# A change to a kernel

A Trainium2 kernel in raw Bass. Each change is traced through the code before it is run; then its result is given, and at the end why.

## The inputs

From the reference program:

~~~python
kernel_name = 'mk_conv_seq_d4_conv_nhwc384_r4_611aa4'
~~~

The reference program's inputs, by name, type and shape:

~~~text
x: float32 [4, 32, 32, 96]
L0_conv_sin: float32 [32, 32, 8]
L0_conv_cos: float32 [32, 32, 8]
L0_conv_mask: float32 [12, 1024, 1024]
L0_conv_pos_w: float32 [3, 3, 1, 96]
L0_conv_pos_b: float32 [96]
L0_conv_ln1_g: float32 [96]
L0_conv_ln1_b: float32 [96]
L0_conv_q_w: float32 [96, 96]
L0_conv_q_b: float32 [96]
L0_conv_k_w: float32 [96, 96]
L0_conv_k_b: float32 [96]
L0_conv_v_w: float32 [96, 96]
L0_conv_v_b: float32 [96]
L0_conv_lepe_w: float32 [5, 5, 1, 96]
L0_conv_lepe_b: float32 [96]
L0_conv_out_w: float32 [96, 96]
L0_conv_out_b: float32 [96]
L0_conv_ln2_g: float32 [96]
L0_conv_ln2_b: float32 [96]
L0_conv_fc1_w: float32 [96, 384]
L0_conv_fc1_b: float32 [384]
L0_conv_fc2_w: float32 [384, 96]
L0_conv_fc2_b: float32 [96]
L0_conv_dw_w: float32 [3, 3, 1, 384]
L0_conv_dw_b: float32 [384]
L1_conv_ln_g: float32 [96]
L1_conv_ln_b: float32 [96]
L1_conv_w_in: float32 [384, 96]
L1_conv_w_out: float32 [96, 192]
L1_conv_f_wih_fw: float32 [288, 192]
L1_conv_f_whh_fw: float32 [288, 96]
L1_conv_f_bih_fw: float32 [288]
L1_conv_f_bhh_fw: float32 [288]
L1_conv_f_wih_rv: float32 [288, 192]
L1_conv_f_whh_rv: float32 [288, 96]
L1_conv_f_bih_rv: float32 [288]
L1_conv_f_bhh_rv: float32 [288]
L1_conv_b_wih_fw: float32 [288, 192]
L1_conv_b_whh_fw: float32 [288, 96]
L1_conv_b_bih_fw: float32 [288]
L1_conv_b_bhh_fw: float32 [288]
L1_conv_b_wih_rv: float32 [288, 192]
L1_conv_b_whh_rv: float32 [288, 96]
L1_conv_b_bih_rv: float32 [288]
L1_conv_b_bhh_rv: float32 [288]
L2_conv_n1_g: float32 [96]
L2_conv_n1_b: float32 [96]
L2_conv_w_in: float32 [96, 192]
L2_conv_b_in: float32 [192]
L2_conv_k_conv: float32 [3, 3, 1, 192]
L2_conv_on_g: float32 [192]
L2_conv_on_b: float32 [192]
L2_conv_w_out: float32 [192, 96]
L2_conv_b_out: float32 [96]
L2_conv_n2_g: float32 [96]
L2_conv_n2_b: float32 [96]
L2_conv_w1: float32 [96, 384]
L2_conv_b1: float32 [384]
L2_conv_w2: float32 [384, 96]
L2_conv_b2: float32 [96]
L3_conv_n1_g: float32 [96]
L3_conv_n1_b: float32 [96]
L3_conv_w_in: float32 [96, 192]
L3_conv_b_in: float32 [192]
L3_conv_k_conv: float32 [3, 3, 1, 192]
L3_conv_on_g: float32 [192]
L3_conv_on_b: float32 [192]
L3_conv_w_out: float32 [192, 96]
L3_conv_b_out: float32 [96]
L3_conv_n2_g: float32 [96]
L3_conv_n2_b: float32 [96]
L3_conv_w1: float32 [96, 384]
L3_conv_b1: float32 [384]
L3_conv_w2: float32 [384, 96]
L3_conv_b2: float32 [96]
~~~

## The kernel

This version passes the check below. Parts that the changes do not touch are left out, as marked.

~~~python
import concourse.bass as bass
from concourse import mybir
from concourse.alu_op_type import AluOpType as ALU
from contextlib import ExitStack, contextmanager
F = mybir.dt.float32
BF = mybir.dt.bfloat16
H16 = mybir.dt.float16
ACT = mybir.ActivationFunctionType
AX = mybir.AxisListType
NB = 4
HH = 32
L = HH * HH
N = NB * L
C = 96
# ... lines 15 to 18 left out
BANK = 512
def cols(b):
    return slice(b * L, (b + 1) * L)
# ... lines 22 to 47 left out
def border(padded, width):
    _, _, rows, columns = padded.shape
    inner = slice(width, rows - width)
    return [padded[:, :, 0:width, :], padded[:, :, rows - width:rows, :],
            padded[:, :, inner, 0:width], padded[:, :, inner, columns - width:columns]]
def layernorm(nc, tag, src, dst, gain, bias, means, eps, beside=None, extra=None):
    average, collect, spread = means
    blocks = L // 128
    with ExitStack() as ctx:
# ... lines 57 to 61 left out
        parts = [sb(f"parts{i}", [128, 128], BF) for i in range(2)]
        mean = [ctx.enter_context(nc.psum_tensor(f"{tag}_mean{i}", [C, L], F)) for i in range(2)]
        factor = ctx.enter_context(nc.psum_tensor(f"{tag}_factor", [C, L], F))
        factor = [factor, mean[0], mean[1], factor]
        var = ctx.enter_context(nc.psum_tensor(f"{tag}_var", [128, BANK], F))
        mean_ok, centered, squared, var_ok, rooted, inverted, split, spread_ok, scaled = map(
# ... lines 68 to 75 left out
        def _(pe):
# ... lines 77 to 91 left out
            def spread_out(b):
# ... lines 93 to 97 left out
                for j in range(blocks):
                    mm = pe.matmul(factor[b][:, j * 128:(j + 1) * 128], spread[:, j, 0:C], parts[b % 2][:, :],
                                   start=(j % 4 == 0), stop=True, skip_group_check=True)
# ... lines 101 to 118 left out
        def _(ve):
# ... lines 120 to 122 left out
            def invert(b):
                inv, to = inverse[b % 2], parts[b % 2]
# ... lines 125 to 127 left out
                ve.tensor_scalar(to[:, :], inv[:, :], 1.0, None, ALU.mult).then_inc(split, 1)
                ve.wait_ge(split, 4 * b + 1)
                ve.tensor_tensor(inv[64:128, :], inv[64:128, :], to[64:128, :], ALU.subtract).then_inc(split, 1)
                ve.wait_ge(split, 4 * b + 2)
                ve.tensor_scalar(to[64:128, :], inv[64:128, :], 1.0, None, ALU.mult).then_inc(split, 1)
                ve.wait_ge(split, 4 * b + 3)
                ve.tensor_tensor(to[96:128, :], inv[96:128, :], to[96:128, :], ALU.subtract).then_inc(split, 1)
            def scale(b):
# ... lines 136 to 144 left out
            scale(0)
            invert(2)
            scale(1)
            invert(3)
            scale(2)
            if extra:
                extra.add_folded(ve)
            scale(3)
# ... lines 153 to 182 left out
def project(nc, tag, sources, weight, tiles, rows, finish, engine, beside=None):
    ring = 4
    with ExitStack() as ctx:
        product = [ctx.enter_context(nc.psum_tensor(f"{tag}_product{k}", [128, L], F)) for k in range(ring)]
# ... lines 187 to 211 left out
def depthwise(nc, tag, jobs, size, on_tensor, batch=tuple(range(NB)), ident=None, beside=None):
    work = [(k, b, half) for k in range(len(jobs)) for b in batch for half in range(2)]
    own, shared = work[:len(work) - on_tensor], work[len(work) - on_tensor:]
# ... lines 215 to 217 left out
    with ExitStack() as ctx:
        sem = lambda name: ctx.enter_context(semaphore(nc, f"{tag}_{name}"))
        tap_done, ident_ok, diag_ok, summed, taken = map(sem, ("tap_done", "ident", "diag", "summed", "taken"))
# ... lines 221 to 224 left out
        out_ps = [ctx.enter_context(nc.psum_tensor(f"{tag}_sum{i}", [P, BANK], F)) for i in range(8)]
        block = ctx.enter_context(nc.Block())
        HALF = HH // 2
        part = lambda t, b, rows: t[:, cols(b)].rearrange("p (y x) -> p y x", y=HH)[:, 0:rows]
# ... lines 229 to 238 left out
        def _(act):
            if not made:
                act.wait_ge(ident_ok, 2)
            for k in diag_jobs:
                for tap in range(T_):
                    act.activation(diag[k][:, tap, :], ident[:, :], ACT.Identity,
                                   scale=jobs[k][1][:, tap:tap + 1]).then_inc(diag_ok, 1)
# ... lines 246 to 269 left out
        def _(ve):
            done = 0
            for k in range(len(jobs)):
                padded, taps, bias, addend, out = jobs[k]
                images = [(b, HALF * sum((k, b, half) in own for half in range(2))) for b in batch]
                images = [(b, rows) for b, rows in images if rows]
                for tap in range(T_):
                    dy, dx = tap // size, tap % size
                    for b, rows in images:
                        window = padded[:, b, dy:dy + rows, dx:dx + HH]
                        dst = part(out, b, rows)
# ... lines 281 to 284 left out
                        elif tap == 0:
                            ve.scalar_tensor_tensor(dst, window, taps[:, 0:1], part(addend, b, rows), ALU.mult,
# ... lines 287 to 292 left out
                if bias is not None and addend is not None:
                    for b, rows in images:
                        ve.wait_ge(tap_done, done - len(images) + 1)
                        dst = part(out, b, rows)
# ... lines 297 to 300 left out
NG = 3
T = 16
NC = L // T
GC = 2 * NB
# ... lines 305 to 307 left out
def gate_tiles(nc, ctx):
    sb = lambda n, shape, dt=F: ctx.enter_context(nc.sbuf_tensor("g_" + n, shape, dt, side="right"))
    return dict(w_out=sb("w_out", [C, 2, C]), w_in=sb("w_in", [C, 4 * C]),
                wi=sb("wi", [C + 2, 2, 2, ND * NG, 128], H16), wp=sb("wp", [C + 1, 2, ND * NG, 128], H16),
                unscale=sb("unscale", [C, 2]), of_x=sb("of_x", [C + 2, 1], mybir.dt.int32))
def gate_loads(nc, ctx, d, gates):
    raw = lambda n, rows: ctx.enter_context(nc.sbuf_tensor("g_" + n, [rows, ND * NG, C], F))
    gates.update(wih=[raw(f"wih{k}", GATE_ROWS[k]) for k in range(2)], whh=raw("whh", C + 1),
                 loaded=ctx.enter_context(semaphore(nc, "g_loaded")))
    return [(gates["wih"][0][:, :, :], d["L1_wih"][0:C]), (gates["wih"][1][:, :, :], d["L1_wih"][C:2 * C + 2]),
            (gates["whh"][:, :, :], d["L1_whh"]), (gates["w_in"][:, :], d["L1_w_in"]),
            (gates["w_out"][:, :, :], d["L1_w_out"].rearrange("(s p) c -> p s c", p=C))]
GATE_LOADS = 5
def down_and_gates(nc, tag, x, h, w, gates):
# ... lines 322 to 324 left out
    wi, wp, unscale, of_x, wih, whh, w_in = (gates[n] for n in ("wi", "wp", "unscale", "of_x", "wih", "whh", "w_in"))
    recycle(nc)
    with ExitStack() as c:
        tmp = lambda n, s, dt=F: c.enter_context(nc.sbuf_tensor("g_" + n, s, dt))
        sem = lambda n: c.enter_context(semaphore(nc, f"g_{n}"))
        magnitude = [tmp(f"magnitude{k}", [C + 2, ND * NG, C]) for k in range(2)]
# ... lines 331 to 336 left out
        scale, negated = tmp("scale", [C + 2, 1], I32), tmp("negated", [C + 2, 1])
        of_wih, of_wih_negated = tmp("of_wih", [C + 2, 1]), tmp("of_wih_negated", [C + 2, 1])
        ring = 3
        product = [c.enter_context(nc.psum_tensor(f"{tag}_product{k}", [C, L], F)) for k in range(ring)]
        in_rows, small = (c.enter_context(nc.psum_tensor(f"g_{n}", s, F))
# ... lines 342 to 344 left out
        ident_ok, absolute, magnitude_read, reached, bounded, reduced, turned, picked, sent, high = map(
            sem, ("ident_ok", "absolute", "magnitude_read", "reached", "bounded", "reduced", "turned", "picked", "sent",
                  "high"))
        guarded, floored, widest, divided, scaled_by, whh_scaled, wih_scaled, part0 = map(
# ... lines 349 to 352 left out
        def _(po):
# ... lines 354 to 360 left out
            po.memset(wp[:, :, :, C:128], 0.0)
        @block.scalar
        def _(act):
            act.wait_ge(gates["loaded"], 16 * GATE_LOADS)
            act.activation(gain_size[:, :], gates["gain"][:, :], ACT.Abs).then_inc(absolute, 1)
            act.activation(offset_size[:, :], gates["offset"][:, :], ACT.Abs).then_inc(absolute, 1)
# ... lines 367 to 372 left out
            act.activation(wp[:, 0, :, 0:C], whole, ACT.Copy).then_inc(high, 1)
# ... lines 374 to 377 left out
        def _(pe):
            for b in range(NB):
                if b >= ring:
                    pe.wait_ge(taken, b - ring + 1)
                for k in range(2):
# ... lines 383 to 388 left out
                    if b == 0 and k == 0:
                        pe.wait_ge(reached, 1)
                        for m in range(2):
                            mm = pe.matmul(bound[:, m:m + 1], w_in_size[:, m * C:(m + 1) * C], reach[:, :],
                                           start=(m == 0), stop=True, skip_group_check=True)
# ... lines 394 to 404 left out
        def _(ve):
# ... lines 406 to 442 left out
            ve.tensor_scalar(scale[:, :], divisor[:, :].bitcast(I32), -1.0, (254 + 14) * E23, ALU.mult,
# ... lines 444 to 447 left out
            by = scale[:, :].bitcast(F)
# ... lines 449 to 452 left out
                                    ALU.mult).then_inc(scaled_by, 1)
            ve.wait_ge(scaled_by, 4)
            of_gate = lambda t: t.rearrange("p (d g) c -> p d g c", g=NG)
            keep_way, update = of_gate(whole), of_gate(whole)[:, :, 1, :]
            ve.tensor_scalar(keep_way[:, :, 0, :], keep_way[:, :, 0, :], by[0:C + 1], None, ALU.mult)
            ve.tensor_scalar(keep_way[:, :, 2, :], keep_way[:, :, 2, :], by[0:C + 1], None, ALU.mult)
            ve.tensor_scalar(update, update, negated[0:C + 1, :], None, ALU.mult).then_inc(whh_scaled, 1)
            for k in range(2):
                of = of_gate(wih[k][:, :, :])
                for g, factor in ((0, of_wih), (1, of_wih_negated), (2, of_wih)):
                    op = ve.tensor_scalar(of[:, :, g, :], of[:, :, g, :], factor[0:K[k], :], None, ALU.mult)
                op.then_inc(wih_scaled, 1)
            add(1)
            ve.wait_ge(high, 1)
            ve.tensor_tensor(wp[:, 1, :, 0:C], whole, wp[:, 0, :, 0:C], ALU.subtract)
            add(2)
            for k in range(2):
                ve.wait_ge(part0, k + 1)
                ve.tensor_tensor(wi[0:K[k], k, 1, :, 0:C], wih[k][:, :, :], wi[0:K[k], k, 0, :, 0:C], ALU.subtract)
            add(3)
def gru_phase(nc, inner, Y, wi, wp, unscale, ema):
    with ExitStack() as c:
        def sb(n, s, d=F): return c.enter_context(nc.sbuf_tensor("g_" + n, s, d))
        def sem(n): return c.enter_context(semaphore(nc, "g_" + n))
        hp = [sb(f"hp{u}", [97, GC, 2], H16) for u in range(2)]
# ... lines 478 to 493 stand in the diff
                   for uk, t in n_bank.items()}
        column = lambda u, t: t if u == 0 else T - 1 - t
        def projections(pe, chunk, items):
            k = chunk % 2
# ... lines 498 to 507 stand in the diff
        @block.tensor
        def _(pe):
            pe.wait_ge(init, 4)
            projections(pe, 0, items)
            for s in range(L):
                chunk, t = divmod(s, T)
# ... lines 514 to 540 stand in the diff
                ve.memset(gates[u][:, :, :], 0.0).then_inc(init, 1)
                ve.wait_ge(init, 2 * u + 1)
                ve.memset(gates[u][:, :, 2:3], 1.0)
                ve.memset(hp[u][0:96, :, :], 0.0)
                ve.memset(hp[u][96:97, :, 1], 1.0)
                ve.memset(hp[u][96:97, :, 0], 0.0)
                ve.memset(hs[u][:, :, :, :], 0.0).then_inc(init, 1)
            ve.wait_ge(init, 4)
# ... lines 549 to 564 stand in the diff
                ve.wait_ge(n_and_zh[u], 2 * s + 2)
                keep = flat(gates[u][:, :, 0:6:3])
                ve.tensor_tensor_scan(flat(hp[u][0:C]), keep, flat(e1[u][:, :, :]), 0.0, ALU.mult,
                                      ALU.subtract).then_inc(h1_ok[u], 1)
                ve.tensor_tensor_scan(flat(hs[u][:, t % 2]), keep, flat(e1[u][:, :, :]), 0.0, ALU.mult,
                                      ALU.subtract).then_inc(h_ok[u], 1)
            def low_part(u, t, s):
                ve.wait_ge(h_ok[u], s + 1)
                ve.tensor_tensor(hp[u][0:C, :, 0], hs[u][:, t % 2, :, 1], hp[u][0:C, :, 1],
                                 ALU.subtract).then_inc(h2_ok[u], 1)
            for s in range(L):
                chunk, t = divmod(s, T)
                k = chunk % 2
                before_n(0, k, t, s)
                z_times_h(0, t, s)
                new_h(0, t, s)
                before_n(1, k, t, s)
                low_part(0, t, s)
                z_times_h(1, t, s)
                new_h(1, t, s)
                low_part(1, t, s)
        @block.scalar
        def _(act):
            to_gate, to_tanh = act.alloc_register("g_to_gate"), act.alloc_register("g_to_tanh")
            act.reg_load(to_gate, unscale[0:1, 0:1].bitcast(mybir.dt.int32))
            act.reg_load(to_tanh, unscale[0:1, 1:2].bitcast(mybir.dt.int32))
            act.preload_act_table(ACT.Sigmoid)
            for s in range(L):
# ... lines 593 to 602 stand in the diff
        @block.gpsimd
        def _(po):
            yv = Y[:, :, :].rearrange("p d (b t) -> p d b t", b=NB)
            for s in range(L):
                for u in range(2):
                    po.wait_ge(h_ok[u], s + 1)
                    if u:
                        po.sem_inc(seen, 1)
                    h = hs[u][:, s % 2, :, 1].rearrange("p (d b) -> p d b", d=2)
# ... lines 612 to 622 stand in the diff
LAG = 2
BESIDE = (0, 1, 2, 3)
OTHER_TAPS = [tap for tap in range(25) if tap != 12]
def attention(nc, mask, first_masks, first_mask_in, q_rows, k_rows, v_tokens, o_parts, first_parts, first_parts_in,
              vpad, lepe, lepe_w):
    with ExitStack() as ctx:
        sb = lambda name, shape, dt=F: ctx.enter_context(nc.sbuf_tensor("a_" + name, shape, dt))
        sem = lambda name: ctx.enter_context(semaphore(nc, "a_" + name))
        masks = [first_masks, [sb(f"mask1{c}", [128, L]) for c in range(4)]]
        qs = [sb(f"q{i}", [KR, BANK], BF) for i in range(2)]
        ks = [sb(f"k{i}", [KR, L], BF) for i in range(2)]
        vs = [sb(f"v{i}", [128, 8, 32]) for i in range(2)]
        negated = [sb(f"negated{i}", [128, L]) for i in range(4)]
        negmax = [sb(f"negmax{i}", [128, 1]) for i in range(4)]
        probs = [sb(f"probs{i}", [128, L]) for i in range(2)]
        probs_t = [sb(f"probs_t{i}", [128, 8, BANK]) for i in range(2)]
        o_sb = [sb(f"o_sb{i}", [128, BANK]) for i in range(2)]
        ident = sb("ident", [128, 128])
        term = sb("term", [C, HH, HH])
        convolved = sem("convolved")
        scores = [ctx.enter_context(nc.psum_tensor(f"a_scores{i}", [128, L], F)) for i in range(2)]
        turned = [ctx.enter_context(nc.psum_tensor(f"a_turned{i}", [128, 4, 128], F)) for i in range(3)]
        o_ps = ctx.enter_context(nc.psum_tensor("a_o", [128, BANK], F))
        def turned_bank(half, m):
            return turned[m % 2] if half == 0 else turned[2]
        qk_in = [sem(f"qk_in{i}") for i in range(2)]
# ... lines 649 to 665 left out
        def _(sp):
            def body(h, first, last):
                for half in range(2):
                    for b in range(NB):
                        p = b % 2
                        g = h * GROUPS_PER_HEAD + half * NB + b
                        if not (first and half == 0 and b < 2):
                            sp.wait_ge(scored, 4 * (g - 1))
                        one = slice(h, h + 1) if isinstance(h, int) else bass.ds(h, 1)
                        k = k_rows[b, one].rearrange("o c j t -> (o c j) t")
                        q = q_rows[b, one, :, :, half * BANK:(half + 1) * BANK].rearrange("o i c t -> (o i c) t")
                        sp.dma_start(ks[p][:, :], k.unsqueeze(0).broadcast_to([3, 3 * HD, L])
                                     ).then_inc(qk_in[p], 16)
                        sp.dma_start(qs[p][:, :], q.unsqueeze(1).broadcast_to([3 * HD, 3, BANK])
                                     ).then_inc(qk_in[p], 16)
                        if not (first and half == 0 and b < 3):
# ... lines 682 to 684 left out
                            gone = one if (b == 3 or half == 1) else (slice(h - 1, h) if isinstance(h, int)
# ... lines 686 to 705 left out
        def _(po):
# ... lines 707 to 725 left out
            def body(h, first, last):
                for half in range(2):
                    for b in range(NB):
                        g = h * GROUPS_PER_HEAD + half * NB + b
                        if not (first and half == 0 and b < 2):
# ... lines 731 to 733 left out
                        po.sem_inc(v_may, 1)
                        po.wait_ge(convolved, done(g))
                        po.tensor_copy(vs[b % 2][:, :, 0:8], head).then_inc(v_ok, 1)
                        if b == 1 and not (last and half == 1):
                            mask_load(h if half == 0 else h + 1, 1 - half, not (half == 0 and first))
# ... lines 739 to 754 left out
        def _(pe):
# ... lines 756 to 768 left out
            def values(g, p, part, guard):
                if part == 0:
# ... lines 771 to 773 left out
                if guard and part == 0:
                    pe.wait_ge(o_taken, g)
                for j in range(4):
                    kt = 4 * part + j
                    mm = pe.matmul(o_ps[32 * j:32 * j + 32, :], vs[p][:, kt, :], probs_t[p][:, kt, :],
                                   start=(part == 0), stop=(part == 1), tile_position=(0, 32 * j))
                if part == 1:
# ... lines 781 to 791 left out
            def body(h, first, last):
                for m, gi, c in chunk_steps():
                    n = h * CHUNKS_PER_HEAD + m
                    g = h * GROUPS_PER_HEAD + gi
                    if first and m == 0:
                        score(0, 0, 0, 0, 0, False)
                    if not (last and m == CHUNKS_PER_HEAD - 1):
                        ga = gi + (c == 3)
                        score(n + 1, (c + 1) % 4, ga % 2, h * GROUPS_PER_HEAD + ga, m + 1, not (first and m < 1))
                    if not (first and m == 0):
                        turn(n - 1, (m - 1) % CHUNKS_PER_HEAD, first and m < 3, first and m < 2)
                    if c == 2 and not (first and gi == 0):
                        values(g - 1, (gi - 1) % 2, 0, not (first and gi < 2))
                    if c == 0 and not (first and gi < 2):
# ... lines 806 to 812 left out
        def copy_turned(eng, half, n, m, g, gi, first):
            eng.wait_ge(turned_ok[half], n + 1)
            if m % 4 == 0 and not (first and gi < 2):
# ... lines 816 to 823 left out
        def _(ve):
            def body(h, first, last):
                for m, gi, c in chunk_steps():
# ... lines 827 to 832 left out
                    if not (first and m < 4):
                        ve.wait_ge(expd, n - 3)
                    ve.sem_inc(max_may, 1)
                    ve.tensor_tensor_reduce(out=negated[m % 4][:, :], in0=scores[m % 2][:, :],
                                            in1=masks[half][c][:, :], scale=-1.0, scalar=3.0e38, op0=ALU.add,
                                            op1=ALU.min, accum_out=negmax[m % 4][:, :]).then_inc(maxed, 1)
                    if not (first and m < LAG):
                        copy_turned(ve, 0, n - LAG, (m - LAG) % CHUNKS_PER_HEAD,
                                    h * GROUPS_PER_HEAD + (m - LAG) // 4, ((m - LAG) // 4) % GROUPS_PER_HEAD, first)
# ... lines 842 to 846 left out
        def _(act):
# ... lines 848 to 852 left out
            def body(h, first, last):
                for m, gi, c in chunk_steps():
# ... lines 855 to 857 left out
                    if not (first and m < 2):
                        act.wait_ge(turned_ok[1], n - 1)
                    act.activation(probs[m % 2][:, :], negated[m % 4][:, :], ACT.Exp, bias=negmax[m % 4][:, :],
                                   scale=-1.0).then_inc(expd, 1)
                    if not (first and m == 0):
                        copy_turned(act, 1, n - 1, (m - 1) % 32, h * GROUPS_PER_HEAD + (m - 1) // 4,
                                    ((m - 1) // 4) % GROUPS_PER_HEAD, first)
                    if c == 1 and not (first and gi < 2):
                        take_o(g - 2, (gi - 2) % GROUPS_PER_HEAD, not (first and gi < 4))
# ... lines 867 to 871 left out
def bass_program(nc, d):
    RETIRED.clear()
    q_rows = nc.dram_tensor("q_rows", [NB, NH, 3, HD, L], BF, kind="Internal").ap()
    k_rows = nc.dram_tensor("k_rows", [NB, NH, HD, 3, L], BF, kind="Internal").ap()
    o_parts = nc.dram_tensor("o_parts", [NH, 2, NB, 4, 9, BANK], F, kind="Internal").ap()
    with ExitStack() as ctx:
        x = ctx.enter_context(nc.sbuf_tensor("x", [C, N], F))
        eps5 = ctx.enter_context(nc.sbuf_tensor("eps5", [128, 1], F))
        eps6 = ctx.enter_context(nc.sbuf_tensor("eps6", [128, 1], F))
# ... lines 881 to 883 left out
        chosen = ctx.enter_context(nc.sbuf_tensor("chosen", [128, 8], F))
        def constants(po, ready, chosen_ok):
# ... lines 886 to 893 left out
            for n, part in enumerate(PARTS):
                po.wait_ge(ready, 2 + n)
                op = po.affine_select(out=chosen[:, :], in_=chosen[:, :], compare_op=ALU.not_equal, fill=1.0,
                                      base=-part, pattern=[[-1, 8]], channel_multiplier=1)
# ... lines 898 to 900 left out
        with ExitStack() as gates_ctx:
            gates = retention_block(nc, d, x, v, vector_pairs, means, eps6, constants, chosen, q_rows, k_rows, o_parts,
# ... lines 903 to 910 left out
            gru_block(nc, x, v, means, eps5, gates, preparation)
# ... lines 912 to 918 left out
def packed_vectors(nc, ctx, d):
    out, pairs = {}, []
    for table, names, rows in (("channel_vectors", CHANNEL_VECTORS, C), ("hidden_vectors", HIDDEN_VECTORS, 128)):
        t = ctx.enter_context(nc.sbuf_tensor(table, [rows, sum(tiles for _, tiles in names)], F))
        at = 0
        for name, tiles in names:
            out[name] = t[:, at:at + tiles]
            at += tiles
# ... lines 927 to 936 left out
def feed_forward(nc, d, x, xn, h, w, gates):
    tag = "m0"
    recycle(nc)
    with ExitStack() as ctx:
        sb = lambda name, shape, dt=F: ctx.enter_context(nc.sbuf_tensor(f"{tag}_{name}", shape, dt))
        loads = gate_loads(nc, ctx, d, gates)
        with ExitStack() as c2:
            pad = [c2.enter_context(nc.sbuf_tensor(f"{tag}_pad{f}", [128, NB, HH + 2, HH + 2], F)) for f in range(FT)]
            def borders_and_loads(block):
                @block.sync
                def _(sp):
                    for dst, src in loads:
                        sp.dma_start(dst, src).then_inc(gates["loaded"], 16)
# ... lines 950 to 965 left out
        down_and_gates(nc, tag + "_down", x, h, w, gates)
def rows_and_values(nc, v, xn, weights, vw, tables, rows, vt, vpad, lepe, lepe_w):
    jobs = [(b, side) for b in range(NB) for side in "qk"]
    with ExitStack() as c:
# ... lines 970 to 972 left out
        parts = [sb(f"parts{i}", [C, 3, L], BF) for i in range(ring)]
        turned = [sb(f"turned{i}", [C, 2, L]) for i in range(4)]
        product = [c.enter_context(nc.psum_tensor(f"r_product{i}", [C, L], F)) for i in range(3)]
        tokens = [c.enter_context(nc.psum_tensor(f"r_tokens{i}", [128, 4, 128], F)) for i in range(2)]
        rows_ready, values_ready, tokens_ready = sem("rows_ready"), sem("values_ready"), sem("tokens_ready")
        rotated, values_taken, tokens_taken = sem("rotated"), sem("values_taken"), sem("tokens_taken")
        summed, part0, rest0, part1, part2 = map(sem, ("summed", "part0", "rest0", "part1", "part2"))
# ... lines 980 to 982 left out
        piece = lambda n, p: parts[n % ring][:, p, :]
# ... lines 984 to 1032 left out
        def _(act):
# ... lines 1034 to 1036 left out
            def centre(b):
                act.wait_ge(values_taken, b + 1)
                act.activation(lepe[:, cols(b)].rearrange("c (y x) -> c y x", y=HH), vpad[:, b, 2:2 + HH, 2:2 + HH],
                               ACT.Identity, bias=v["L0_lepe_b"][:, :], scale=lepe_w[:, 12:13])
# ... lines 1041 to 1066 left out
        def _(sp):
            for n, (b, side) in enumerate(jobs):
                sp.wait_ge(part2, n + 1)
                if side == "k":
                    sp.dma_start(rows["k"][b].rearrange("h c j t -> (h c) j t"),
                                 parts[n % ring][:, :, :]).then_inc(sent[n % ring], 16)
                else:
                    for i in range(3):
                        sp.dma_start(rows["q"][b, :, i], parts[n % ring][:, i, :]).then_inc(sent[n % ring], 16)
            for i in range(ring):
                sp.wait_ge(sent[i], sent_by(len(jobs) + i))
def retention_block(nc, d, x, v, vector_pairs, mean96, eps6, constants, chosen, q_rows, k_rows, o_parts, gates_ctx):
    with ExitStack() as outer:
# ... lines 1080 to 1091 left out
        with ExitStack() as ctx:
# ... lines 1093 to 1100 left out
            rest += [(vw[0:C, :], d["L0_v_w"]), (vw[C:C + 1, :], d["L0_v_b"].rearrange("(o c) -> o c", o=1)),
                     (lepe_w[:, :], d["L0_lepe_w"])] + [
                         (trig[n][:, :], d["L0_" + n].unsqueeze(0).broadcast_to([NH, HD, L])) for n in trig]
# ... lines 1104 to 1109 left out
            with nc.sbuf_tensor("r_xpad", [C, NB, HH + 2, HH + 2], F) as xpad,                     nc.sbuf_tensor("r_pos_ident", [C, C], F) as pos_ident:
                with ExitStack() as c:
# ... lines 1112 to 1137 left out
                    def _(act):
# ... lines 1139 to 1148 left out
                        act.activation(mean96[2][:, :, :], chosen[:, :].unsqueeze(2).broadcast_to([128, 8, 128]), ACT.Copy)
# ... lines 1150 to 1169 left out
        gates = gate_tiles(nc, gates_ctx)
        gates.update(gain=v["L1_ln_g"], offset=v["L1_ln_b"])
        recycle(nc)
        with ExitStack() as ctx:
            sb = lambda name, shape, dt=F: ctx.enter_context(nc.sbuf_tensor("o_" + name, shape, dt))
            sem = lambda name: ctx.enter_context(semaphore(nc, "o_" + name))
            later_parts = {b: sb(f"part{b}", [C, 4, 2, BANK]) for b in range(1, NB)}
            part = [first_parts] + [[later_parts[b][:, j] for j in range(4)] for b in range(1, NB)]
# ... lines 1178 to 1180 left out
            inverse = [ctx.enter_context(nc.psum_tensor(f"o_inverse{i}", [C, 2, BANK], F)) for i in range(2)]
            product = [ctx.enter_context(nc.psum_tensor(f"o_product{i}", [C, 2, BANK], F)) for i in range(2)]
            loaded = [first_parts_in] + [sem(f"loaded{b}") for b in range(1, NB)]
            norm_in, head_ok, later_ok, halved, summed, pairs_ok, inv_ok, spread_ok, normed, ready, taken = map(
# ... lines 1185 to 1187 left out
            def loads_of(eng, half):
# ... lines 1189 to 1191 left out
                for b in range(1, NB):
                    for j in range(4):
                        eng.dma_start(part[b][j][:, half, :], o_parts[:, half, b, j, 0:8, :]).then_inc(loaded[b], 16)
# ... lines 1195 to 1201 left out
            def _(po):
# ... lines 1203 to 1209 left out
                for b in range(NB):
                    po.wait_ge(loaded[b], 16 * 8)
                    po.tensor_tensor(part[b][2], part[b][2], part[b][3], ALU.add).then_inc(later_ok, 1)
# ... lines 1213 to 1248 left out
            def _(ve):
                def first_half(b):
                    p = part[b]
                    ve.wait_ge(loaded[b], 16 * 8)
                    ve.tensor_tensor(p[0], p[0], p[1], ALU.add).then_inc(halved, 1)
                def sum_of(b):
                    p, o = part[b], total[b % 2][:, :, :]
# ... lines 1256 to 1283 left out
        with ExitStack() as ctx:
# ... lines 1285 to 1288 left out
            feed_forward(nc, d, x, xn, hidden, mlp_w, gates)
    return gates
def project_and_split(nc, xn, w_in, of_x, y, z, inner, ema):
    with ExitStack() as ctx:
        sem = lambda name: ctx.enter_context(semaphore(nc, "s_" + name))
        product = [ctx.enter_context(nc.psum_tensor(f"s_in_product{m}", [C, L], F)) for m in range(4)]
        ready, part0, split, gated, ones_ok = map(sem, ("in_ready", "part0", "split", "gated", "ones_ok"))
        by = of_x[0:C, 0:1].bitcast(F)
        block = ctx.enter_context(nc.Block())
        parts = lambda h, b: [inner[0:C, h, p, b, T:T + L] for p in range(2)]
# ... lines 1299 to 1309 left out
        def _(act):
            for b in range(NB):
                for h in range(2):
                    act.wait_ge(ready, 4 * b + h + 1)
                    act.activation(parts(h, b)[0], product[h][:, :], ACT.Identity, scale=by).then_inc(part0, 1)
# ... lines 1315 to 1333 left out
def gru_block(nc, x, v, mean96, eps5, gates, ema):
    with ExitStack() as outer:
        z = outer.enter_context(nc.sbuf_tensor("s_z", [C, 2, N], F))
        y = outer.enter_context(nc.sbuf_tensor("s_y", [C, 2, N], F))
        with ExitStack() as mid:
# ... lines 1339 to 1343 left out
            inner = mid.enter_context(nc.sbuf_tensor("s_inner", [C + 2, 2, 2, NB, L + 2 * T], H16))
# ... lines 1345 to 1391 left out
    w.update(raw=raw, w_in=sb("w_in_g", [C, 2 * C]), w_out=sb("w_out_g", [C, 2, C + 1]), w1=sb("w1_g", [C, FFN]),
             w2=sb("w2", [128, FT, C + 1]), taps=sb("taps", [C, 2, TAPS]), in_bias=sb("in_bias", [C, 2]),
             plain=sb("plain", [C, 2]), bias=sb("bias", [C + 1, 2]), up_bias=sb("up_bias", [128, FT]))
# ... lines 1395 to 1400 left out
class EmaPreparation:
# ... lines 1402 to 1412 left out
    def begin(self, c, c_norm):
        nc = self.nc
        tmp = lambda name, shape, dt=F: c.enter_context(nc.sbuf_tensor("e_" + name, shape, dt))
# ... lines 1416 to 1418 left out
        both = c_norm.enter_context(nc.psum_tensor("e_folded", [128, BANK], F))
# ... lines 1420 to 1438 left out
        po.affine_select(out=ident[:, :], in_=ident[:, :], compare_op=ALU.not_equal, fill=1.0, base=0,
                         pattern=[[-1, 128]], channel_multiplier=1).then_inc(set_up, 1)
        po.affine_select(out=centre[:, 0:C], in_=centre[:, 0:C], compare_op=ALU.not_equal, fill=1.0 - 1.0 / C,
                         base=0, pattern=[[-1, C]], channel_multiplier=1).then_inc(set_up, 1)
        po.affine_select(out=uncentre[0:C, :], in_=uncentre[0:C, :], compare_op=ALU.not_equal, fill=1.0, base=0,
                         pattern=[[-1, C]], channel_multiplier=1).then_inc(set_up, 1)
        po.wait_ge(set_up, 3)
        po.memset(uncentre[C:C + 1, :], 1.0)
        po.affine_select(out=self.collect[2 * C][:, :, :, :], in_=self.collect[2 * C][:, :, :, :],
                         compare_op=ALU.not_equal, fill=0.5 / C, base=0, pattern=[[1, TURNS], [0, 4], [-1, 32]],
                         channel_multiplier=0)
    def fold(self, pe):
        pe.wait_ge(self.loaded, 16 * len(self.loads_))
        for i, w in enumerate(self.layers):
            raw, to = w["raw"], self.folded[:, i, :]
# ... lines 1454 to 1456 left out
            for m in range(2):
                pe.matmul(to[0:C, m:m + 1], raw["w_in"][:, m * C:(m + 1) * C], w["n1_b"], start=False, stop=True,
                          skip_group_check=True)
# ... lines 1460 to 1463 left out
    def centre_biases(self, pe):
        pe.wait_ge(self.set_up, 2)
        pe.wait_ge(self.plain_ok, 4)
        for i, w in enumerate(self.layers):
            mm = pe.matmul(self.centred[:, i, :], self.centre[:, :], w["plain"][:, :], start=(i == 0), stop=True,
                           skip_group_check=True)
# ... lines 1470 to 1518 left out
def ema_layers(nc, layers, x, out, matrices):
# ... lines 1520 to 1522 left out
    own = lambda i: slice((i % NB) * L, (i % NB + 1) * L)
    part = lambda i, h: slice((i % NB) * L + h * BANK, (i % NB) * L + (h + 1) * BANK)
    bank = lambda h: slice(h * BANK, (h + 1) * BANK)
    R = C + 1
    with ExitStack() as c:
# ... lines 1528 to 1541 left out
        ring = [c.enter_context(nc.psum_tensor(f"e_ring{i}", [128, BANK], F)) for i in range(2)]
        f_centred, f_var, f_spread, in_ready = map(sem, ("f_centred", "f_var", "f_spread", "in_ready"))
        m_var, m_spread, up_ready, down_ready = map(sem, ("m_var", "m_spread", "up_ready", "down_ready"))
# ... lines 1545 to 1553 left out
        f_split, m_split, e_split = map(sem, ("f_split", "m_split", "e_split"))
# ... lines 1555 to 1566 left out
        def _(sp):
            for i in range(NB, ITEMS):
                sp.wait_ge(unloaded, 2 * (i - NB + 1))
                sp.dma_start(out[:, own(i)], x[:, own(i)]).then_inc(stored, 16)
            sp.wait_ge(stored, 16 * NB)
        @block.tensor
        def _(pe):
# ... lines 1574 to 1585 left out
            def turn_pairs(e, pairs):
                for p in pairs:
                    if p >= 2:
                        pe.wait_ge(turn_taken, TURNS * e + p - 1)
                    for s in range(2):
                        j = (2 * p + s) % TURNS
                        for m in range(2):
                            t = local[e % 2][:, m, :]
                            tile = t[:, j * 128:(j + 1) * 128] if p < TURNS // 2 else t[:, j:L:TURNS]
                            at = (2 * s + m) * C
                            mm = pe.transpose(turn[p % 2][:, at:at + C], tile, ident[0:C, 0:C])
                    mm.then_inc(turned, 1)
            def mix_tile(m):
# ... lines 1599 to 1602 left out
                for j in range(TURNS):
                    for h in range(2):
                        mm = pe.matmul(mix[m][0:C, h * BANK + j:(h + 1) * BANK:TURNS], tokens[:, TURNS + j, w],
                                       along_columns[:, h * 64:(h + 1) * 64], start=False, stop=(j == TURNS - 1),
                                       skip_group_check=True)
# ... lines 1608 to 1723 left out
        def _(act):
# ... lines 1725 to 1752 left out
            for k in slots:
                f, v, e, m, g = stages(k)
                if f is not None:
                    if f < NB:
                        act.wait_ge(f_centred, 2 * (f + 1))
                        act.activation(f_squares[:, :], mix[0][0:C, :], ACT.Square).then_inc(f_squared, 1)
                        act.activation(res[:, own(f)], mix[0][0:R, :], ACT.Copy).then_inc(f_copied, 1)
                    else:
                        act.wait_ge(m_added, 2 * (f - NB + 1))
                        act.activation(f_squares[:, :], res[0:C, own(f)], ACT.Square).then_inc(f_squared, 1)
                if e is not None:
                    take_turns(e, range(0, 2))
                if g is not None:
                    for h in range(2):
                        act.wait_ge(whole, 2 * (g - NB) + h + 1)
                        act.activation(x[:, part(g, h)], ring[h][0:C, :], ACT.Copy).then_inc(unloaded, 1)
                if m is not None:
                    act.wait_ge(e_added, 2 * (m + 1))
                    act.activation(m_squares[:, :], res[0:C, own(m)], ACT.Square).then_inc(m_squared, 1)
# ... lines 1772 to 1797 left out
        def _(ve):
# ... lines 1799 to 1809 left out
            def invert(inv, dev, parts, rooted, i, inverted, done):
# ... lines 1811 to 1813 left out
                ve.tensor_scalar(parts[:, :], inv[:, :], 1.0, None, ALU.mult).then_inc(done, 1)
                ve.wait_ge(done, 4 * i + 1)
                ve.tensor_tensor(inv[64:128, :], inv[64:128, :], parts[64:128, :], ALU.subtract).then_inc(done, 1)
                ve.wait_ge(done, 4 * i + 2)
                ve.tensor_scalar(parts[64:128, :], inv[64:128, :], 1.0, None, ALU.mult).then_inc(done, 1)
                ve.wait_ge(done, 4 * i + 3)
                ve.tensor_tensor(parts[96:128, :], inv[96:128, :], parts[96:128, :], ALU.subtract).then_inc(done, 1)
# ... lines 1821 to 1826 left out
            def add_back(ready, i, column, added):
                for h in range(2):
                    ve.wait_ge(ready, 2 * i + h + 1)
                    ve.scalar_tensor_tensor(res[:, part(i, h)], ring[h][0:R, :], weights(i)["bias"][:, column:column + 1],
                                            res[:, part(i, h)], ALU.add, ALU.add).then_inc(added, 1)
# ... lines 1832 to 1930 left out
~~~

## The check

Each version is built for the chip and then run in the instruction-level simulator with its race detector on. The run must end, and the outputs must be finite and agree with the reference within bounds. A version can fail by a data race, a semaphore race, a deadlock, NaN or inf, wrong values, a read of memory that it has not written, or a refusal by the build. The simulator fills memory that was never written with NaN and refuses most reads of bytes that still belong to an earlier tile. The race detector takes semaphore waits and drains, with what follows from them, as order. Queue order serves between TensorE's matmuls and transposes, except in the row-tile case below; on another engine it does not order a compute instruction's write after an earlier compute instruction's read, whatever the distance. It also counts as data races, when nothing orders them, two engines on one PSUM bank and 32-partition quadrant, reads included; two matmuls from different row tiles of one tiling mode into one bank and quadrant; and two Pool instructions in which different Q7 cores both read or both write the same 16 partitions, the cores being counted from each operand's start partition. A wait on an engine's compute instruction covers its earlier compute instructions. Most reads of SBUF or PSUM bytes last written under another tensor's name are refused, padding included.

## Change 1, to the kernel above

~~~diff
--- before.py
+++ after.py
@@ -478,16 +478,18 @@
         gates = [sb(f"gates{u}", [C, GC, 6]) for u in range(2)]
         e1 = [sb(f"e1{u}", [C, GC, 2]) for u in range(2)]
         hs = [sb(f"hs{u}", [C, 2, GC, 2]) for u in range(2)]
-        zr_bank = {(u, k): c.enter_context(nc.psum_tensor(f"g_zr{u}{k}", [128, 2, 2, NB, 2 * T], F))
-                   for u in range(2) for k in range(2)}
+        r_bank = {(u, k): c.enter_context(nc.psum_tensor(f"g_r{u}{k}", [128, 4, 2 * NB, T], F))
+                  for u in range(2) for k in range(2)}
         n_bank = {(u, k): c.enter_context(nc.psum_tensor(f"g_n{u}{k}", [128, 4, 2 * NB, T], F))
                   for u in range(2) for k in range(2)}
-        tn = {uk: t[0:C, 3].rearrange("p c t -> p (c t)")[:, 0:GC * 3].rearrange("p (c e) -> p c e", e=3)
-              for uk, t in n_bank.items()}
+        tn = {uk: t[0:C, 1].rearrange("p c t -> p (c t)")[:, 0:GC * 3].rearrange("p (c e) -> p c e", e=3)
+              for uk, t in r_bank.items()}
+        reset = {(u, k): r_bank[u, k][:, 0] for u in range(2) for k in range(2)}
+        update = {(u, k): n_bank[u, k][:, 3] for u in range(2) for k in range(2)}
         init, seen = sem("init"), sem("seen")
         pair = lambda n: [sem(f"{n}{u}") for u in range(2)]
-        h1_ok, h2_ok, zr_mm, n_and_gates, pre, n_and_zh, h_ok, y_ok = map(
-            pair, ("h1", "h2", "zr_mm", "n_and_gates", "pre", "n_and_zh", "h", "y"))
+        h1_ok, h2_ok, r_mm, n_and_reset, pre, n_and_zh, h_ok, y_and_update = map(
+            pair, ("h1", "h2", "r_mm", "n_and_reset", "pre", "n_and_zh", "h", "y_and_update"))
         block = c.enter_context(nc.Block())
         flat = lambda t: t.rearrange("p c e -> p (c e)")
         n_terms = {uk: t[:, 0:3].rearrange("p a c t -> p (a c) t").rearrange("p (c e) t -> p c e t", e=3)
@@ -498,10 +500,10 @@
             for d, g, half, i in items:
                 u, K, (px, pw) = d // 2, (96, 98)[half], PRODUCTS[i]
                 at = T + chunk * T if u == 0 else L - chunk * T
-                o = n_terms[u, k][:, (d % 2) * NB:(d % 2 + 1) * NB, 2, :] if g == 2 else \
-                    zr_bank[u, k][:, 1 - g, d % 2, :, 0:T]
+                own = slice((d % 2) * NB, (d % 2 + 1) * NB)
+                o = n_terms[u, k][:, own, 2, :] if g == 2 else (reset, update)[g][u, k][:, own, :]
                 x = inner[0:K, half, px, :, at:at + T]
-                first = d % 2 == 0 and half == 0 and g != 1 and i == 0
+                first = d % 2 == 0 and half == 0 and g != 2 and i == 0
                 pe.matmul(o, wi[0:K, half, pw, d * NG + g, :], x, start=first, stop=False, skip_group_check=True)
         items = [(d, g, half, i) for d in range(ND) for g in range(NG) for half in range(2)
                  for i in range(len(PRODUCTS))]
@@ -514,27 +516,30 @@
                 k = chunk % 2
                 for u in range(2):
                     at = column(u, t)
-                    for e, ok, parts in ((1, h1_ok, 2), (0, h2_ok, 1)):
-                        pe.wait_ge(ok[u], s + 1)
-                        for g in range(2):
-                            for d in range(2):
-                                for part in range(parts):
-                                    mm = pe.matmul(zr_bank[u, k][:, 1 - g, d, :, at],
-                                                   wp[0:97, part, (2 * u + d) * NG + g, :],
-                                                   hp[u][0:97, d * NB:(d + 1) * NB, e], start=False,
-                                                   stop=(e == 0), skip_group_check=True)
-                    mm.then_inc(zr_mm[u], 1)
+                    q = 2 * t + u
+                    share = items[q * len(items) // (2 * T):(q + 1) * len(items) // (2 * T)] if chunk + 1 < NC else []
+                    def gate(bank, g, e, parts):
+                        for d in range(2):
+                            for part in range(parts):
+                                mm = pe.matmul(bank[:, d * NB:(d + 1) * NB, at],
+                                               wp[0:97, part, (2 * u + d) * NG + g, :],
+                                               hp[u][0:97, d * NB:(d + 1) * NB, e], start=False,
+                                               stop=(e == 0), skip_group_check=True)
+                        return mm
+                    pe.wait_ge(h1_ok[u], s + 1)
+                    gate(reset[u, k], 0, 1, 2)
+                    gate(update[u, k], 1, 1, 2)
+                    pe.wait_ge(h2_ok[u], s + 1)
+                    gate(reset[u, k], 0, 0, 1).then_inc(r_mm[u], 1)
+                    gate(update[u, k], 1, 0, 1)
                     for d in range(2):
                         for part in range(2):
                             mm = pe.matmul(n_terms[u, k][:, d * NB:(d + 1) * NB, 0:2, at],
                                            wp[0:97, part, (2 * u + d) * NG + 2, :],
                                            hp[u][0:97, d * NB:(d + 1) * NB, :],
                                            start=False, stop=(part == 1), skip_group_check=True)
-                    mm.then_inc(n_and_gates[u], 1)
-                    q = 2 * t + u
-                    if chunk + 1 < NC:
-                        projections(pe, chunk + 1,
-                                    items[q * len(items) // (2 * T):(q + 1) * len(items) // (2 * T)])
+                    mm.then_inc(n_and_reset[u], 1)
+                    projections(pe, chunk + 1, share)
         @block.vector
         def _(ve):
             for u in range(2):
@@ -549,16 +554,16 @@
             for u in range(2):
                 ve.sem_inc(h1_ok[u], 1)
                 ve.sem_inc(h2_ok[u], 1)
-                ve.sem_inc(y_ok[u], 1)
+                ve.sem_inc(y_and_update[u], 1)
             ema.scale_weights(ve)
             ema.scan_matrices(ve)
             def before_n(u, k, t, s):
-                ve.wait_ge(n_and_gates[u], 2 * s + 2)
+                ve.wait_ge(n_and_reset[u], 2 * s + 2)
                 ve.tensor_tensor_scan(flat(tn[u, k]), flat(gates[u][:, :, 0:6:2]),
                                       flat(n_terms[u, k][0:C, :, :, column(u, t)]),
                                       0.0, ALU.mult, ALU.add).then_inc(pre[u], 1)
             def z_times_h(u, t, s):
-                ve.wait_ge(y_ok[u], s + 1)
+                ve.wait_ge(y_and_update[u], 2 * s + 2)
                 ve.scalar_tensor_tensor(e1[u][:, :, 1], gates[u][:, :, 3], -1.0, hs[u][:, 1 - t % 2, :, 1],
                                         ALU.add, ALU.mult).then_inc(n_and_zh[u], 1)
             def new_h(u, t, s):
@@ -593,10 +598,13 @@
                 chunk, t = divmod(s, T)
                 k = chunk % 2
                 for u in range(2):
-                    zr = zr_bank[u, k][0:C, :, :, :, column(u, t)].rearrange("p g d b -> p g (d b)")
-                    act.wait_ge(zr_mm[u], s + 1)
-                    act.activation(gates[u][:, :, 3:5].rearrange("p c g -> p g c"), zr, ACT.Sigmoid,
-                                   scale=to_gate).then_inc(n_and_gates[u], 1)
+                    at = column(u, t)
+                    act.wait_ge(r_mm[u], s + 1)
+                    act.activation(gates[u][:, :, 4], reset[u, k][0:C, :, at], ACT.Sigmoid,
+                                   scale=to_gate).then_inc(n_and_reset[u], 1)
+                    act.wait_ge(n_and_reset[u], 2 * s + 2)
+                    act.activation(gates[u][:, :, 3], update[u, k][0:C, :, at], ACT.Sigmoid,
+                                   scale=to_gate).then_inc(y_and_update[u], 1)
                     act.wait_ge(pre[u], s + 1)
                     act.activation(e1[u][:, :, 0], tn[u, k][:, :, 2], ACT.Tanh,
                                    scale=to_tanh).then_inc(n_and_zh[u], 1)
@@ -612,11 +620,11 @@
                     token = s if u == 0 else L - 1 - s
                     to = yv[:, :, :, token:token + 1]
                     if s < L // 2:
-                        po.tensor_copy(to, h.unsqueeze(3)).then_inc(y_ok[u], 1)
+                        po.tensor_copy(to, h.unsqueeze(3)).then_inc(y_and_update[u], 1)
                     else:
                         if s == L // 2:
-                            po.wait_ge(y_ok[1 - u], L // 2 + 1)
-                        po.tensor_tensor(to, to, h.unsqueeze(3), ALU.add).then_inc(y_ok[u], 1)
+                            po.wait_ge(y_and_update[1 - u], L + 2)
+                        po.tensor_tensor(to, to, h.unsqueeze(3), ALU.add).then_inc(y_and_update[u], 1)
 KR = 9 * HD
 GROUPS_PER_HEAD = 2 * NB
 CHUNKS_PER_HEAD = 4 * GROUPS_PER_HEAD
~~~

### Trace

1. Hunks in order.
- Bank declarations: `zr_bank` becomes `r_bank` `[128, 4, 2 * NB, T]`. `tn` moves from `n_bank` index 3 to `r_bank` index 1. `reset` is `r_bank[:, 0]` and `update` is `n_bank[:, 3]`. Semaphores become `r_mm`, `n_and_reset`, `y_and_update`.
- `projections`: g=0 goes to `reset`, g=1 to `update`, and the `first` condition becomes `g != 2`.
- Tensor loop: reset and update gates run separately, with `r_mm` incremented after the low reset part and `n_and_reset` after the n matmuls.
- Vector: `y_and_update` is seeded, `before_n` waits on `n_and_reset`, and `z_times_h` waits for `2 * s + 2`.
- Scalar: one sigmoid becomes two, for reset and then update.
- Pool: increments `y_and_update`; the wait at half becomes `L + 2`.

2. Space. Old `zr_bank` held 2·2·4·32 = 512 fp32 per partition. New `r_bank` holds 4·8·16 = 512 fp32, which is 2 KiB or one bank. Four r banks and four n banks make eight, as before. `tn` needs GC·3 = 24 of the 128 columns at index 1. `n_terms` takes indices 0 to 2 of `n_bank`, so `update` at index 3 overlaps no bytes of it. Shapes agree: `own` picks 4 of 8 columns and T = 16 tokens.

3. Does the new `first` rule erase sums? Items run by d, then g. For u=0, d=0, g=0 starts `r_bank`; g=1 then starts `n_bank` through `update`; g=2 follows without start and overwrites, because its bits are clear. The Trainium skill on PSUM says `first_mm` clears the whole bank's bits, so the start must precede every other group there. It does: g=1 comes before g=2, and d=1 (d=3 for u=1) has no start. `tn` in `r_bank` is written by VectorE, which leaves the bits alone, and no matmul adds at index 1. This closes.

4. Do next-chunk projections meet old readers? At chunk c, t=0, u=0, the share writes banks of the other k, last used in chunk c-1. Before it PE waited `h1_ok[0]` and `h2_ok[0]` at s+1, covering step s-1's scans and hence its tanh and update reads. Items for u=1 begin at the middle of the list, at q = 16, t = 8, far after its own step. In the last chunk `share` is empty and the call does nothing.

5. Semaphore `y_and_update[u]`: one seed, one ACT increment per step, one Pool increment per step. At s=0 the wait is 2 = seed + ACT(0). At s=1 it is 4 = 1 + 2 + 1, which needs Pool(0). Could ACT run ahead and supply Pool's part? ACT(s+1) needs `r_mm` s+2, which needs `h1_ok` s+2, from `new_h(s)` after this very wait. Pool(s) needs `h_ok` s+1, also later. So 2s+2 has one composition.

6. Pool at s = 512 for u=0 waits `y_and_update[1] >= 1026` = 1 + 513 + 512. ACT's 513th increment for u=1 belongs to step 512 and needs `h1_ok[1]` and `h2_ok[1]` of 513, from step 511. VectorE step 512 for u=0 needs only Pool up to 511, so nothing waits back on the blocked Pool instruction. No cycle arises; 512 Pool increments for u=1 are included. For u=1 at 512, semaphore 0 has already passed 1026.

7. Semaphore `n_and_reset[u]`: ACT reset and PE n matmul each add one per step. At s=0 the wait is 2; at s=1 it is 4. Neither can run ahead, as both depend on the previous step's h. ACT's own wait on it is satisfiable, since PE's n matmuls depend on no ACT work of that step.

8. Bank sharing in `r_bank`. ACT reads `reset` after `r_mm`; PE meanwhile writes `n_bank` (update, n). VectorE writes `tn` only after ACT's reset increment, so `r_bank` sees one engine. ACT's tanh reads `tn` after `pre`, and PE's next reset matmul waits on `h1_ok`, which follows `n_and_zh` from that tanh. This side is ordered.

9. Bank sharing in `n_bank`. PE's writes end at `mm.then_inc(n_and_reset[u], 1)`. Who goes next? VectorE: `ve.wait_ge(n_and_reset[u], 2 * s + 2)`, then the scan with input `n_terms[u, k][0:C, :, :, column(u, t)]`, in `n_bank[u, k]`. ScalarE: `act.wait_ge(n_and_reset[u], 2 * s + 2)`, then `act.activation(gates[u][:, :, 3], update[u, k][0:C, :, at], ...)`, and `update` is `n_bank[u, k][:, 3]`. Both engines are released by the same value. At s=0, u=0: value 2 frees the scan over `n_bank[0,0]` and the sigmoid over `n_bank[0,0]`, both on partitions 0 to 95.

10. Does any line order those two? ACT's wait for `pre[u]` stands after the update sigmoid. VectorE's wait for `y_and_update` stands in `z_times_h`, after `before_n`. The reset increment precedes both. For u=1, `before_n(1, ...)` follows `new_h(0)`, which orders it after ACT's u=0 work only; step s's update sigmoid for u=1 again shares the same release. So no edge exists in either direction, at any step. The columns differ, but the Trainium skill on PSUM says ScalarE read with VectorE read in one bank and quadrant raises the collision even at disjoint columns.

11. Gates bytes: the scan reads columns 0, 2, 4 while ACT writes column 3, so no byte meets. Column 3's rewrite at s+1 follows `h2_ok`, hence the last scan of step s that read `keep`. The moved accumulations add no other conflict.

12. Forecast: counts, starts and space hold. The update sigmoid and the n scan are both released by `n_and_reset` at 2s+2 and read one PSUM bank and quadrants with nothing between them, already at the first step. A bank conflict is what should be met first.

Verdict before the run: it fails with a data race (chance of passing: 3 in 100).

### Result

The version failed with a data race.

~~~text
PsumBankConflict: PSUM bank conflict (core 0): DVE READ(g_n00) and the earlier Activation READ(g_n00) both use PSUM bank 4, partitions 0-31, and nothing orders them: the earlier instruction is Activation instruction #1037 and engine DVE is only synchronized with Activation instructions through #1036.
Prior Instruction I-66585 : ACT Activation wait:S[g_n_and_reset0]>=2 out=[dt.float32@g_gates0_set+3:[[48, 96], [6, 8]]] in=[dt.float32@g_n00_set+384:[[512, 96], [16, 8]], 0, R[Activation_g_to_gate], 0] func=ActivationFunctionType.Sigmoid  update:S[g_y_and_update0]++1
Current Instruction I-48146 : DVE TensorScalarPtr wait:S[g_n_and_reset0]>=2 out=[dt.float32@g_r00_set+128:[[512, 96], [1, 24]]] in=[dt.float32@g_gates0_set:[[48, 96], [2, 24]], 0, dt.float32@g_n00_set:[[512, 96], [16, 24]]] op0=AluOpType.mult reverse0=False op1=AluOpType.add reverse1=False apply_transpose=False is_tensor_scalar_addr=False is_scalar_tensor_tensor=True is_tensor_tensor_scan=True negate_second_output=False  update:S[g_pre0]++1
~~~

## Trying a fix

Steps 9 and 10 found this. Activation #1037 is the update sigmoid, the DVE instruction the n scan; both read g_n00 in bank 4 after g_n_and_reset0 reaches 2. This repair orders them; waiting on `pre` in ScalarE keeps the scan from waiting for the sigmoid.

~~~diff
--- before.py
+++ after.py
@@ -603,10 +603,9 @@
                     act.activation(gates[u][:, :, 4], reset[u, k][0:C, :, at], ACT.Sigmoid,
                                    scale=to_gate).then_inc(n_and_reset[u], 1)
-                    act.wait_ge(n_and_reset[u], 2 * s + 2)
-                    act.activation(gates[u][:, :, 3], update[u, k][0:C, :, at], ACT.Sigmoid,
-                                   scale=to_gate).then_inc(y_and_update[u], 1)
                     act.wait_ge(pre[u], s + 1)
                     act.activation(e1[u][:, :, 0], tn[u, k][:, :, 2], ACT.Tanh,
                                    scale=to_tanh).then_inc(n_and_zh[u], 1)
+                    act.activation(gates[u][:, :, 3], update[u, k][0:C, :, at], ACT.Sigmoid,
+                                   scale=to_gate).then_inc(y_and_update[u], 1)
         @block.gpsimd
         def _(po):
~~~

`pre` follows the n scan, which itself waited for the n matmuls, so the update sigmoid then has `n_bank` alone. The next matmuls there wait for `h1_ok`, which follows `z_times_h` and its wait for that sigmoid. The counts stay 2s+2, and the scan needs nothing from the moved sigmoid, so no cycle appears at step 512 either. The remaining risk is a conflict elsewhere in the split banks that the first one hid. Chance of passing: 90 in 100.

The patched version passed the check.

The run confirms that, with the update sigmoid placed after `act.wait_ge(pre[u], s + 1)`, the check finds no data race or deadlock; the patched version was not run on a chip. The patch cures the fault and keeps both split gates. It gives up the update sigmoid's overlap with the n scan, and `z_times_h` now also waits for the tanh. Placing the sigmoid between the `pre` wait and the tanh would also order it after the scan.

## Why change 1 failed

The deciding rule is in the check's text: two engines on one PSUM bank and 32-partition quadrant conflict, reads included. Before the change one sigmoid read both gates in `zr_bank`, a bank apart from the one that the scan read, and its increment of `n_and_gates` held back the scan.

A run on a chip could be harmed: the skill measured ScalarE-read against VectorE-read raising `PSUM_COLLISION`, with mostly wrong data. Whether these two reads would overlap there was not tried.

The trace in hindsight. The forecast was right, and steps 9 and 10 decided it.

Step 8's "`r_bank` sees one engine" holds as one engine at a time: PE, ScalarE and VectorE all use that bank, in turn, held apart by `r_mm`, `n_and_reset`, `pre` and `h1_ok`. Its conclusion of order for that bank stands.

The first result says nothing of the semaphore counts of steps 5 and 6, nor of step 7's beyond the wait for 2 at s=0. The patched version keeps `y_and_update` and `n_and_reset` with the same thresholds on VectorE and Pool, and passed.

To carry over. When a change moves a matmul result into another PSUM bank, list every engine that reads or writes that bank and check that waits order any two engines whose accesses share a 32-partition quadrant of it; two readers released by the same semaphore value, with no other order between them, are unordered, and reads of disjoint columns still conflict.
